# A change to a kernel

A Trainium2 kernel in raw Bass. Each change is traced through the code before it is run; then its result is given, and at the end why.

## The inputs

From the reference program:

~~~python
kernel_name = 'mk_conv_preact_d4_conv_nchw64_r2_d1e8b8'
~~~

The reference program's inputs, by name, type and shape:

~~~text
x: float32 [32, 32, 32, 32]
L0_conv_Wg: float32 [32, 8]
L0_conv_bg: float32 [8]
L0_conv_Wexp: float32 [8, 32, 32, 3, 3]
L0_conv_bexp: float32 [8, 32]
L1_conv_w_route: float32 [4, 32]
L1_conv_b_route: float32 [4]
L1_conv_w_experts: float32 [4, 32, 32, 3, 3]
L2_conv_codebook: float32 [512, 32]
L3_conv_w_grid: float32 [18, 32]
L3_conv_b_grid: float32 [18]
L3_conv_w_conv: float32 [32, 32, 3, 3]
~~~

## The kernel

This version passes the check below. Parts that the changes do not touch are left out, as marked.

~~~python
from contextlib import ExitStack
import numpy as np
import concourse.bass as bass
from concourse import mybir
ALU = mybir.AluOpType
ACT = mybir.ActivationFunctionType
AX = mybir.AxisListType
F32 = mybir.dt.float32
U32 = mybir.dt.uint32
B, C, H, W = 32, 32, 32, 32
PIX = H * W
IMG = 4
GROUPS = B // IMG
P = IMG * C
PS = 8
NV = H // PS + 1
PATCHES = NV * NV
WIN = PS + 2
G0 = NV * PS + 2
WROW = WIN * WIN
CUT = PS * WIN
E0 = 8
# ... lines 23 to 25 left out
TAPS = 9
# ... lines 27 to 29 left out
KC = NBLK // XB
XW = BLK + 1
SET = IMG
HALVES = 2
HELD = 4
TURNED = 3
DENSE = 3
STRUNG = HALVES * DENSE
FETCHED = TAPS - STRUNG
TENTS = 3
SPREADS = 4
# ... lines 41 to 48 left out
CODES = 512
# ... lines 50 to 55 left out
EXPERT = 3 * C * 3 * C
PICK = EXPERT // 2
ITEMS = PATCHES * IMG
SLICES = 3
XS = IMG * NV * CUT
# ... lines 61 to 72 stand in the diff
    ctx = ExitStack()
    with ctx:
        def sb(name, shape, dt=F32):
            return ctx.enter_context(nc.sbuf_tensor(name, shape, dt))
        def bank(name):
            return ctx.enter_context(nc.psum_tensor(name, [128, 512], F32))
        def sem(name):
            return ctx.enter_context(nc.semaphore(name))
        ident = sb("ident_sb", [128, 128])
        spread = sb("spread", [2 * E0, 2, C])
        ones = sb("ones_sb", [128, 128])
        rank = sb("rank_sb", [ITEMS, E0])
        grid = sb("grid_sb", [128, 2, TILES * TAPS])
        wg = sb("wg_sb", [C, E0])
        bg = sb("bg_sb", [ITEMS, E0])
# ... lines 88 to 90 left out
        cb2 = sb("cb2", [128, CODES])
        negone = sb("negone", [C, 1])
# ... lines 93 to 97 left out
        kept = sb("kept", [128, KEPT, PIX])
# ... lines 99 to 104 left out
        arena = sb("arena", [128, 2 * SLICE + IMG * KC * XW * 2 * C])
        slice0 = sb("slice0", [128, SLICE])
        slices = [slice0[:], arena[:, 0:SLICE], arena[:, SLICE:2 * SLICE]]
        xs0 = [a[0:3 * C, 0:XS].rearrange("p (i n s) -> p i n s", i=IMG, s=CUT) for a in slices]
        w0 = [a[0:3 * C, XS:].rearrange("p (n i d o) -> p n i d o", i=IMG, d=3, o=C) for a in slices]
        win = arena[:, 0:PATCHES * WROW].rearrange("p (n s) -> p n s", s=WROW)
        pairs = sb("pairs", [128, IMG, EIGHTH, 2, C])
        zrow = arena[0:96, PICK:PICK + ZCUTS * 128].rearrange("p (m n) -> p m n", m=ZCUTS)
        raw = arena[:, 2 * SLICE:].rearrange("p (k i n) -> p k i n", k=KC, i=IMG)
        wsum = sb("wsum", [128, PATCHES])
        feat = sb("feat", [ITEMS, C])
        feat_t = sb("feat_t", [C, ITEMS])
# ... lines 117 to 123 stand in the diff
        yc = yc_sb[:]
        yb = arena[:, SLICE:SLICE + NV * ROWN]
        xp1 = sb("xp1", [128, G1 * G1])
        sm1 = sb("sm1", [128, 4, IMG, E1])
# ... lines 128 to 132 left out
        code = sb("code", [128, HEAVY, IMG, 8], U32)
        words = sb("words", [128, HEAVY, IMG, C])
        q2 = arena[:, SLICE + NV * ROWN:SLICE + NV * ROWN + PIX]
        pos = sb("pos", [128, 2, IMG, TILES * TAPS])
        near = sb("near", [128, 2, IMG, TILES, STRUNG, XW])
        block = sb("block", [128, IMG * TILES, STRUNG])
        rowsum_sb = sb("rowsum", [128, G0, NV])
        rowsum = rowsum_sb[:]
        z = sb("z", [128, TILES, IMG, STRUNG])
        lent = sb("lent", [128, SPREADS * STRUNG * 128 + 2 * IMG * KC * XW * C])
        zs = lent[:, 0:SPREADS * STRUNG * 128].rearrange("p (u n) -> p u n", u=SPREADS)
# ... lines 144 to 147 left out
        place = sb("place", [128, IMG * TILES * FETCHED])
        corner = sb("corner", [128, 2, IMG * TILES * FETCHED], U32)
        fetched = sb("fetched", [128, FETCHES, FETCHED, CORNERS, C])
        weighted = sb("weighted", [128, TURNED, CORNERS, FETCHED, C])
# ... lines 152 to 161 stand in the diff
        cbsq = fin[0:C, 0:CODES]
        P0, P1, P2, P3, P4, P5, P6, PT = [bank(f"bank{n}") for n in range(8)]
# ... lines 164 to 169 stand in the diff
        win_dram = nc.dram_tensor("windows", [IMG, C * PATCHES, WROW], F32).ap()
        sum_dram = nc.dram_tensor("window_means", [IMG, C * PATCHES], F32).ap()
        y_dram = nc.dram_tensor("y_patches", [IMG, C * PATCHES, PS * PS], F32).ap()
        z_dram = [nc.dram_tensor(f"z_rows_{h}", [TILES * IMG, STRUNG * 128], F32).ap() for h in range(2)]
        pairs_dram = [nc.dram_tensor(f"row_pairs_{h}", [IMG * TY * TX, 2 * C], F32).ap() for h in range(2)]
        loaded = sem("loaded")
        loaded_later = sem("loaded_later")
        zeroed = sem("zeroed")
        sq_ready = sem("sq_ready")
        norms_ready = sem("norms_ready")
        x_loaded = [sem(f"x_loaded{n}") for n in range(KEPT)]
        var_ready = sem("var_ready")
        sd_ready = sem("sd_ready")
        win_ready = sem("win_ready")
        win_out = [sem(f"win_out{i}") for i in range(IMG)]
        sliced = [sem(f"sliced{n}") for n in range(SLICES)]
# ... lines 186 to 194 stand in the diff
        feat_turned = sem("feat_turned")
        feat_sb = sem("feat_sb")
        logit_ready = sem("logit_ready")
        diff_ready = sem("diff_ready")
        exp_ready = sem("exp_ready")
        route_ready = sem("route_ready")
        route_t = sem("route_t")
# ... lines 202 to 204 left out
        conv0_done = sem("conv0_done")
# ... lines 206 to 259 left out
        engines = ctx.enter_context(nc.Block())
# ... lines 261 to 276 left out
        def added_by_pool(J):
# ... lines 278 to 280 left out
            name = [name for name, (lo, hi) in PLACE.items() if lo <= reached < hi][0]
# ... lines 282 to 285 left out
        def by_pool(J):
            return POOL_SUMS[J + 1]
        def by_dve(J):
            return J + 1 - POOL_SUMS[J + 1]
# ... lines 290 to 295 stand in the diff
                return max(4 * g - 3, 0)
            return 4 * g + n + (1 if g < GROUPS - 1 else 0)
        @engines.sync
        def _(sp):
            for dst, src in (
                (ident[:], A["ident"]), (spread[:, 0, :], A["gate_of"]),
                (ones[:], A["ones"]), (rank[:], A["first_rank"]), (grid[:], A["grid"]),
                (bg[:], A["bg"].partition_broadcast(ITEMS)), (wg[:], A["Wg"]),
                (row_at[:], A["row_at"]), (column_at[:], A["column_at"].partition_broadcast(128)),
            ):
                sp.dma_start(dst, src).then_inc(loaded, 16)
            sp.wait_ge(zeroed, 1)
            sp.dma_start(spread[0:E0, 1, :], A["bexp"]).then_inc(loaded, 16)
            for i in range(IMG):
                r = slice(C * i, C * (i + 1))
                sp.dma_start(wgrid[r, 2 * TAPS * i:2 * TAPS * (i + 1)], A["w_grid"]).then_inc(loaded, 16)
            def store(b, h):
                sp.wait_ge(fin_ready, 2 * b + h + 1)
                sp.dma_start(A["out"][P * b:P * (b + 1), 512 * h:512 * (h + 1)],
                             fin[:, 512 * h:512 * (h + 1)]).then_inc(stored[h], 16)
            def spread_rows(N):
# ... lines 317 to 323 left out
                src = z_dram[b % 2]
                sp.dma_start(zs[:, N % SPREADS, :],
                             bass.AP(src.tensor, src.offset + STRUNG * 128 * n, [[0, 128], [1, STRUNG * 128]])
                             ).then_inc(spread_in[N % SPREADS], 16)
            def load_picture(b):
# ... lines 329 to 333 left out
                src = pairs_dram[b % 2]
                for q in range(XB):
                    for k in range(KC):
                        x = BLK * (XB * k + q) + 1
                        sp.dma_start(raw[H * q:H * (q + 1), k],
                                     bass.AP(src.tensor, src.offset + 2 * C * (IMG * TX + x),
                                             [[IMG * TX * 2 * C, H], [TX * 2 * C, IMG], [1, XW * 2 * C]])
                                     ).then_inc(picture_loaded[q], 16)
            def pair_top(b):
                dst = pairs_dram[b % 2]
                for i in range(IMG):
                    sp.dma_start(bass.AP(dst.tensor, dst.offset + 2 * C * (TX * i + 1) + C,
# ... lines 346 to 358 left out
                sp.wait_ge(wsum_ready, k + 1)
                sp.dma_start(sum_dram.rearrange("i (c n) -> (i c) n", c=C), wsum[:]).then_inc(wsum_out, 16)
            def features_in(k):
                sp.wait_ge(wsum_out, 16 * (k + 1))
# ... lines 363 to 372 stand in the diff
            def store_weights(k, h):
                sp.wait_ge(w_picked[h], 16 * k)
                sp.dma_start(w_dram[:, h, :], picked).then_inc(w_out, 16)
            def stack_rows(g):
                sp.wait_ge(xn1_ready, g + 1)
                for i in range(IMG):
# ... lines 379 to 394 stand in the diff
                    a = win_dram[i].rearrange("(p c) s -> c p s", c=C)[:, NV * v:NV * (v + 1)]
# ... lines 396 to 405 stand in the diff
                    for J in halves_at(g, name, first, end):
                        half(J)
                full = MOST * C // PATCHES
                def y_out_rows(part, rows, n0, n1):
# ... lines 410 to 418 left out
                        sp.wait_ge(y_out[i], 16 * (2 * g + part + 1))
                        sp.dma_start(yb[C * i + c0:C * i + c1, :],
                                     y_dram[i].rearrange("(c n) s -> c (n s)", c=C)[c0:c1]).then_inc(y_in, 16)
                at("row0", 0, 3)
# ... lines 423 to 432 stand in the diff
                y_out_rows(0, NV - 1, 0, MOST)
                if k:
                    features_in(k)
                y_in_rows(0, 0, full)
# ... lines 437 to 456 left out
                if k:
                    load_slice(k, 0)
                at("norm3")
                if k:
                    load_slice(k, 1)
# ... lines 462 to 465 left out
                at("near", 1)
                if g == 0:
                    for N in range(SPREADS + 1):
                        spread_rows(N)
# ... lines 470 to 477 stand in the diff
                half(J)
            store(GROUPS - 1, 1)
            for h in range(2):
                sp.wait_ge(stored[h], 16 * GROUPS)
        @engines.gpsimd
        def _(pool):
            pool.wait_ge(zeroed, 1)
            for i in range(IMG):
                r = slice(C * i, C * (i + 1))
                pool.dma_start(wroute[r, i, :], A["w_route"]).then_inc(loaded_later, 16)
            pool.dma_start(wmix[:], A["w_mix"]).then_inc(loaded_later, 16)
            pool.dma_start(broute[:], A["b_route"].partition_broadcast(128)).then_inc(loaded_later, 16)
            pool.dma_start(cb2[0:C, :], A["codebook_t"]).then_inc(loaded_later, 16)
            pool.dma_start(bgrid[:], A["b_grid"].partition_broadcast(128)).then_inc(loaded_later, 16)
            for r in range(3):
                pool.dma_start(wc[:, r, :], A["w_conv"][PARTK * r:PARTK * (r + 1), :]).then_inc(loaded_later, 16)
            def pick_weights(k, h):
                pool.wait_ge(expert_ready, k + 1)
                if h > 0:
                    pool.wait_ge(w_out, 16 * (2 * k - 1))
                if h == 0:
# ... lines 499 to 519 stand in the diff
                for x in (0, TX - 1):
                    pool.dma_start(bass.AP(dst.tensor, dst.offset + 2 * C * x,
                                           [[IMG * TX * 2 * C, TY], [TX * 2 * C, IMG], [1, 2 * C]]),
                                   fetched[0:TY, 0].rearrange("p k q c -> p (k q c)")[:, 0:IMG * 2 * C].rearrange(
                                       "p (i n) -> p i n", i=IMG)).then_inc(edges_out[h], 16)
                for y, a in ((0, 0), (TY - 1, 1)):
                    pool.dma_start(bass.AP(dst.tensor, dst.offset + 2 * C * (IMG * TX * y + 1) + C * a,
# ... lines 527 to 529 left out
            def fetch(N, k):
# ... lines 531 to 544 left out
                pool.indirect_dma_start(fetched[:, N % FETCHES, k].rearrange("p q c -> p (q c)"), None,
                                        pairs_dram[b % 2],
                                        bass.IndirectOffsetOnAxis(ap=corner[:, b % 2, at:at + 1], axis=0)
                                        ).then_inc(fetched_in[N % FETCHES], 16)
            def windows(k):
                pool.wait_ge(xn0_ready, k + 1)
                if k > 0:
                    pool.wait_ge(conv0_done, NV * k)
# ... lines 553 to 555 left out
                for v in range(NV):
                    a = grid0[:, PS * v:PS * v + WIN, :]
                    m = pool.tensor_copy(win[:, NV * v:NV * (v + 1), :].rearrange("p n (r q) -> p n r q", q=WIN),
                                         bass.AP(a.tensor, a.offset, [a.ap[0], [PS, NV], [G0, WIN], [1, WIN]]))
                m.then_inc(win_ready, 1)
            def look_up(g, t, i):
# ... lines 562 to 565 left out
                pool.indirect_dma_start(words[:, T % HEAVY, i, :], None, A["codebook"],
                                        bass.IndirectOffsetOnAxis(ap=code[:, T % HEAVY, i, 0:1], axis=0)
                                        ).then_inc(words_in[T % HEAVY], 16)
            def subtract(g):
# ... lines 570 to 572 left out
                shape = [128, IMG * TILES, STRUNG, XW]
                e = near[:, g % 2].rearrange("p i t d x -> p (i t) d x")
                v = pos[:, 0].rearrange("p i (t k) -> p (i t) k", k=TAPS)[:, :, 0:STRUNG].unsqueeze(3)
# ... lines 576 to 578 left out
            def add_columns(J):
                N, d = divmod(J, HALVES)
                y = strip[:, J % HELD]
# ... lines 582 to 590 left out
            def half(J):
                N, d = divmod(J, HALVES)
                if d == 1:
                    fetch(N + FETCHES, 0)
                if J > 0 and added_by_pool(J - 1):
                    add_columns(J - 1)
                if d == 1:
# ... lines 598 to 605 stand in the diff
                k = g + 1 if g + 1 < GROUPS else None
                def at(name, first=0, end=None):
                    for J in halves_at(g, name, first, end):
                        half(J)
# ... lines 610 to 638 left out
        def _(act):
            def load_x(k):
                if k >= KEPT:
                    act.wait_ge(fin_ready, 2 * (k - KEPT + 1))
                act.dma_start(kept[:, k % KEPT, :], A["x"][P * k:P * (k + 1), :]).then_inc(x_loaded[k % KEPT], 16)
# ... lines 644 to 646 left out
            def copy_result(k):
# ... lines 648 to 651 left out
                act.copy(fin[:, 128 * t:128 * (t + 1)], PO).then_inc(result_sb, 1)
            def copy_samples(N):
                act.wait_ge(samp_turned, N + 1)
                act.copy(samp_t[:, N % SET], PT[0:PARTK, 0:384].rearrange("p (r n) -> p r n", r=3)).then_inc(samp_sb, 1)
            def make_tent(N, piece):
# ... lines 657 to 662 left out
                if piece < KC:
                    w = tent[:, N % TENTS].rearrange("p c d n -> p c (d n)")
                    act.activation(w[:, piece], zs[:, N % SPREADS, :], ACT.Abs, bias=row_at[:, piece:piece + 1])
                else:
                    act.drain()
                    w = tent[:, N % TENTS].rearrange("p c d n -> p (c d n)")
                    act.activation(w, w, ACT.Relu, bias=1.0, scale=-1.0).then_inc(tent_ready, 1)
            def order_picture(b, i):
# ... lines 671 to 677 left out
                act.copy(picture[:, b % 2, i].rearrange("p k (c x) -> p k c x", c=C),
                         raw[:, :, i].rearrange("p k (x y c) -> p k y c x", x=XW, y=2)[:, :, 0]).then_inc(picture_ready, 1)
            def half(J):
# ... lines 681 to 685 left out
                if d == 0 and N % GROUP_TILES >= GROUP_TILES - IMG:
                    order_picture(N // GROUP_TILES + 1, N % GROUP_TILES - GROUP_TILES + IMG)
                if d == 0:
                    make_tent(N + 2, 0)
# ... lines 690 to 711 stand in the diff
            def front(g):
                k = g + 1 if g + 1 < GROUPS else None
                def at(name, first=0, end=None):
                    for J in halves_at(g, name, first, end):
                        half(J)
                if k and k >= KEPT:
                    load_x(k)
# ... lines 719 to 737 left out
                def stage(t, i):
# ... lines 739 to 741 left out
                    act.copy(xs2[2 * C * (i % 2):2 * C * (i % 2) + C, i // 2, :], xn2[C * i:C * (i + 1), 128 * t:128 * (t + 1)]).then_inc(staged2, 1)
# ... lines 743 to 757 left out
                for m in range(FLATS):
                    act.wait_ge(cells_t, FLATS * g + m + 1)
                    n = slice(4 * (m % 2), 4 * (m % 2) + 4)
                    act.copy(pairs[:, :, n, m // 2], CELLS[m % 2][:, :].rearrange("p (n i c) -> p i n c", n=4, i=IMG)
# ... lines 762 to 767 left out
                dst = pairs_dram[g % 2]
                for r in range(4):
                    act.dma_start(bass.AP(dst.tensor, dst.offset + 2 * C * (IMG * TX + EIGHTH * r + 1),
# ... lines 771 to 775 left out
                act.copy(zrow, P0[0:96, 0:ZCUTS * 128].rearrange("p (m n) -> p m n", m=ZCUTS)).then_inc(rows_sb, 1)
# ... lines 777 to 785 left out
                at("near", 1)
                if g == 0:
                    for i in range(IMG):
                        order_picture(0, i)
# ... lines 790 to 807 stand in the diff
                half(J)
            copy_samples(ALL - 2)
            copy_samples(ALL - 1)
            copy_result(ALL // SET - 1)
        @engines.vector
        def _(dve):
            def x_of(g):
                return kept[:, g % KEPT, :]
            def stat(src, h):
                dve.bn_stats(stats[:, h, :], src[:, h * 512:(h + 1) * 512])
            def norm(g, n, src, dst):
                for h in range(2):
                    if n == 0 or (n > 1 and h > 0):
                        stat(src, h)
# ... lines 822 to 834 left out
                return dve.tensor_scalar(dst, src if len(dst.shape) == 2 else src.rearrange("p (h w) -> p h w", w=W),
# ... lines 836 to 843 left out
            def prepare():
                for t in (xp1[:], xs2[:], cb2[C:2 * C, :], cb2[2 * C:, :], xn2_sb[:, PIX:]):
                    dve.memset(t, 0.0)
                dve.drain()
                for h in range(2):
                    dve.memset(xs2[2 * C * h + C:2 * C * h + C + 1, :, :], 1.0)
                dve.memset(negone[:], -1.0)
                dve.wait_ge(loaded_later, LOADS_LATER)
                g = grid[:].rearrange("p a (t k) -> p a t k", k=TAPS)
# ... lines 853 to 860 stand in the diff
            def half(J):
                N, d = divmod(J, HALVES)
                b, n = divmod(N, GROUP_TILES)
                t, i = divmod(n, IMG)
# ... lines 865 to 867 left out
                if J >= HELD:
                    if added_by_pool(J - HELD):
                        dve.wait_ge(summed, by_pool(J - HELD))
                    elif all(added_by_pool(j) for j in range(J - HELD + 1, J)):
                        dve.drain()
                y = strip[:, J % HELD].rearrange("p (d c) x -> p d c x", d=DENSE)
# ... lines 874 to 884 left out
                if not added_by_pool(J):
# ... lines 886 to 888 left out
                    dve.tensor_reduce(samp[:, N % TURNED, PARTK * d:PARTK * (d + 1)], strip[:, J % HELD], AX.X, ALU.add
# ... lines 890 to 894 left out
            def corners(g, at):
# ... lines 896 to 905 left out
                for i in range(IMG):
                    n = slice(TILES * FETCHED * i, TILES * FETCHED * (i + 1))
# ... lines 908 to 916 left out
            def add_x(b, h):
                dve.wait_ge(result_sb, TILES * b + 4 * (h + 1))
                c = slice(512 * h, 512 * (h + 1))
                dve.tensor_tensor(fin[:, c], fin[:, c], x_of(b)[:, c], ALU.add).then_inc(fin_ready, 1)
            grid0 = xp0[:].rearrange("p (h w) -> p h w", w=G0)
            def normalise(k):
                dve.wait_ge(x_loaded[k % KEPT], 16 * (k // KEPT + 1))
# ... lines 924 to 926 left out
            def features(k):
                dve.drain()
                a = xp0[:]
                dve.tensor_reduce(rowsum, bass.AP(a.tensor, a.offset, [a.ap[0], [G0, G0], [PS, NV], [1, WIN]]),
# ... lines 931 to 933 left out
                dve.tensor_reduce(wsum[:].rearrange("p (v h) -> p v h", h=NV),
                                  bass.AP(a.tensor, a.offset, [a.ap[0], [PS * NV, NV], [1, NV], [NV, WIN]]),
                                  AX.X, ALU.add)
                dve.drain()
                dve.tensor_scalar(wsum[:], wsum[:], 1.0 / (WIN * WIN), None, ALU.mult).then_inc(wsum_ready, 1)
            def copy_features(k):
                dve.wait_ge(feat_turned, k + 1)
                dve.tensor_copy(feat_t[:], P4[0:C, 128:128 + ITEMS]).then_inc(feat_sb, 1)
            def route(k):
                dve.wait_ge(logit_ready, k + 1)
                dve.tensor_tensor(lg[:, 0], P4[0:ITEMS, 0:E0], bg[:], ALU.add)
                dve.drain()
                dve.tensor_reduce(mx[:, 0:1], lg[:, 0], AX.X, ALU.max)
                dve.drain()
                dve.tensor_scalar(lg[:, 1], lg[:, 0], mx[:, 0:1], None, ALU.subtract).then_inc(diff_ready, 1)
                dve.scalar_tensor_tensor(out=lg[:, 3], in0=lg[:, 0], scalar=mx[:, 0:1], in1=rank[:],
                                         op0=ALU.is_equal, op1=ALU.mult)
# ... lines 951 to 960 stand in the diff
                    m = dve.tensor_scalar(expert[:, h:h + 1], mx[:, 1:2], -2.0, float(2 * E0 + h), ALU.mult, ALU.add)
                m.then_inc(expert_ready, 1)
                dve.tensor_scalar(lg[:, 4], lg[:, 3], mx[:, 1:2], None, ALU.is_equal)
            def gates(k):
# ... lines 965 to 970 left out
            def copy_route(k):
                dve.wait_ge(route_t, k + 1)
                dve.tensor_copy(rt_t[:].rearrange("p n i -> p (n i)"), P4[0:2 * E0, 256:256 + ITEMS]).then_inc(route_t_sb, 1)
            def copy_gates(k):
                dve.wait_ge(gate_done, k + 1)
                dve.tensor_copy(gb[:].rearrange("p a n -> p (a n)"), P4[:, 384:384 + 2 * PATCHES]).then_inc(gate_ready, 1)
            def front(g):
# ... lines 978 to 982 left out
                def gate(v):
                    dve.wait_ge(conv0_done, NV * g + v + 1)
                    y = yc[:, v * ROWN:(v + 1) * ROWN].rearrange("p (n s) -> p n s", s=PS * PS)
                    n = slice(NV * v, NV * (v + 1))
# ... lines 987 to 1028 left out
                dve.tensor_tensor(sm1[:, 1], P0[:, 0:IMG * E1].rearrange("p (i e) -> p i e", e=E1),
# ... lines 1030 to 1076 left out
                def residual(h):
                    c = slice(512 * h, 512 * (h + 1))
                    dve.wait_ge(q_done, TILES * g + 4 * (h + 1))
                    dve.tensor_tensor(q2[:, c], P4[:, :], xn2[:, c], ALU.subtract).then_inc(q_read, 1)
# ... lines 1081 to 1107 left out
                for h in range(2):
                    for a in range(2):
                        src = PP[h][:, 0:ht * IMG * 2 * TAPS].rearrange(
                            "p (t i k a) -> p a i t k", t=ht, i=IMG, a=2)[:, a]
                        dst = pos[:, a].rearrange("p i (t k) -> p i t k", k=TAPS)[:, :, ht * h:ht * (h + 1), :]
                        at_grid = grid[:, a].rearrange("p (t k) -> p t k", k=TAPS)[:, ht * h:ht * (h + 1)].unsqueeze(1)
                        dve.tensor_tensor(dst, src, at_grid.broadcast_to([128, IMG, ht, TAPS]), ALU.add).then_inc(off_read, 1)
# ... lines 1115 to 1120 left out
                px = every[:, 0, :, 0:STRUNG]
                py = every[:, 1, :, 0:STRUNG]
# ... lines 1123 to 1135 left out
                dve.tensor_tensor(z[:].rearrange("p t i d -> p i t d"), u.rearrange("p (i t) d -> p i t d", i=IMG),
                                  py.rearrange("p (i t) d -> p i t d", i=IMG), ALU.add).then_inc(rows_ready, 1)
                at("rows")
                corners(g, every[:, :, :, STRUNG:TAPS])
# ... lines 1140 to 1152 stand in the diff
                half(J)
            add_x(GROUPS - 1, 1)
        @engines.tensor
        def _(pe):
# ... lines 1157 to 1165 left out
            def turn_samples(N):
# ... lines 1167 to 1173 left out
                for r in range(HALVES):
                    pe.transpose(PT[0:PARTK, 128 * r:128 * (r + 1)], samp[:, N % TURNED, PARTK * r:PARTK * (r + 1)],
                                 ident[:])
                for q in range(CORNERS):
                    m = pe.matmul(PT[0:PARTK, 256:384], weighted[:, N % TURNED, q].rearrange("p k c -> p (k c)"), ident[:],
                                  start=(q == 0), stop=(q == CORNERS - 1), is_transpose=True)
                m.then_inc(samp_turned, 1)
            def strips(N, d):
# ... lines 1182 to 1187 left out
                for e in range(DENSE):
                    for c in range(KC):
                        m = pe.matmul(STRIPS[j % 3][:, XW * C * e:XW * C * (e + 1)],
                                      tent[:, N % TENTS, c, DENSE * d + e], picture[:, b % 2, i, c],
# ... lines 1192 to 1200 left out
            def features(k):
                pe.wait_ge(feat_loaded, 16 * (k + 1))
                if k == 0:
                    pe.wait_ge(loaded, LOADS)
# ... lines 1205 to 1210 stand in the diff
            def turn_route(k):
                pe.wait_ge(route_ready, k + 1)
                pe.transpose(P4[0:2 * E0, 256:256 + ITEMS], lg[:, 4:6].rearrange("p a e -> p (a e)"),
                             ident[0:ITEMS, 0:ITEMS]).then_inc(route_t, 1)
            def spread_gates(k):
                pe.wait_ge(route_t_sb, k + 1)
                for a in range(2):
                    for i in range(IMG):
                        m = pe.matmul(P4[C * i:C * (i + 1), 384 + PATCHES * a:384 + PATCHES * (a + 1)], spread[:, a, :],
                                      rt_t[:, :, i], start=True, stop=True)
                m.then_inc(gate_done, 1)
            def front(g):
                k = g + 1 if g + 1 < GROUPS else None
# ... lines 1224 to 1232 stand in the diff
                        pe.wait_ge(conv0_read, NV * g + v - 1)
# ... lines 1234 to 1243 stand in the diff
                    at(f"row{v}")
                conv(NV - 1)
                at("y")
                if k:
                    features(k)
                at("features")
# ... lines 1250 to 1258 stand in the diff
                if g > 0:
                    pe.wait_ge(cells_sb, FLATS * g)
                grid1 = xs1.rearrange("p i (h w) -> p i h w", w=G1)
                for h in range(2):
                    for dx in range(3):
                        for i in range(IMG):
                            m = pe.matmul(PP[h][C * i:C * (i + 1), :], mix[:, i, C * dx:C * (dx + 1)],
                                          grid1[:, i, H // 2 * h:H // 2 * (h + 1), dx:dx + W],
                                          start=(dx == 0), stop=(dx == 2))
                    m.then_inc(conv1_done, 1)
# ... lines 1269 to 1274 stand in the diff
                    pe.wait_ge(staged2, n + 1)
                    if n >= 2:
                        pe.wait_ge(score_read, n - 1)
                    half = slice(2 * C * (i % 2), 2 * C * (i % 2 + 1))
                    pe.matmul(SCORES[n % 2][:, :], xs2[half, i // 2, :], cb2[half, :], start=True, stop=True
                              ).then_inc(score_done, 1)
                def turn_words(t):
# ... lines 1282 to 1287 left out
                    pe.transpose(P4[:, 128 * (t % 4):128 * (t % 4 + 1)],
                                 words[:, T % HEAVY].rearrange("p i c -> p (i c)"), ident[:]).then_inc(q_done, 1)
                for t in range(TILES):
                    for i in range(IMG):
# ... lines 1292 to 1297 stand in the diff
                        if i == 1 and t == 0 and k:
                            turn_route(k)
                        if i == 1 and t == 1 and k:
                            spread_gates(k)
# ... lines 1302 to 1309 stand in the diff
                    n = IMG * 2 * TAPS
                    m = pe.matmul(PP[t // ht][:, n * (t % ht):n * (t % ht + 1)],
                                  xn2[:, 128 * t:128 * (t + 1)], wgrid[:], start=True, stop=True)
                m.then_inc(off_done, 1)
                for f in range(FLATS):
# ... lines 1315 to 1318 left out
                    for n in range(4):
                        first = W * (f // 2) + 4 * (f % 2) + n
                        m = pe.transpose(CELLS[f % 2][:, 128 * n:128 * (n + 1)],
                                         xn2_sb[:, first:first + EIGHTH * 127 + 1:EIGHTH], ident[:])
# ... lines 1323 to 1326 left out
                for m in range(ZCUTS):
                    last = pe.transpose(P0[0:96, 128 * m:128 * (m + 1)], zt[:, 96 * m:96 * (m + 1)], ident[:])
                last.then_inc(rows_turned, 1)
                at("near")
            features(0)
# ... lines 1332 to 1339 stand in the diff
                half(J)
            turn_samples(ALL - 2)
            turn_samples(ALL - 1)
            convolve(ALL // SET - 1)
LOADS = 16 * (10 + IMG)
LOADS_LATER = 16 * (IMG + 4 + 3)
def constants():
    f = np.float32
    gate = np.zeros((2 * E0, C), f)
    gate[E0:] = 1
# ... lines 1350 to 1358 left out
    return {
        "ident": np.eye(128, dtype=f),
        "gate_of": gate,
        "ones": np.ones((128, 128), f),
        "first_rank": np.tile(np.arange(E0, 0, -1, dtype=f), (ITEMS, 1)),
        "grid": grid.reshape(128, 2, TILES * TAPS),
# ... lines 1365 to 1368 left out
def kernel(**inputs):
    import concourse.bacc as bacc
    from concourse.bass_utils import run_bass_kernel_spmd
    a = {k: np.asarray(v) for k, v in inputs.items()}
    arrays = {
        "x": a["x"].reshape(B * C, PIX),
# ... lines 1375 to 1380 stand in the diff
        "w_mix": a["L1_conv_w_experts"].transpose(3, 2, 0, 4, 1).reshape(3 * C, E1, 3 * C),
        "codebook": a["L2_conv_codebook"],
        "codebook_t": a["L2_conv_codebook"].T,
        "w_grid": a["L3_conv_w_grid"].T,
        "b_grid": a["L3_conv_b_grid"],
        "w_conv": a["L3_conv_w_conv"].transpose(2, 3, 1, 0).reshape(TC, C),
    }
    arrays.update(constants())
    arrays = {f"in_{k}": np.ascontiguousarray(v) for k, v in arrays.items()}
    nc = bacc.Bacc("TRN2", target_bir_lowering=False, num_devices=1)
    aps = {k: nc.dram_tensor(f"in_{k}", arrays[f"in_{k}"].shape, mybir.dt.from_np(arrays[f"in_{k}"].dtype),
                             kind="ExternalInput").ap() for k in INPUTS}
# ... lines 1393 to 1395 left out
    return r.results[0]["out"].reshape(B, C, H, W)
~~~

## The check

Each version is built for the chip and then run in the instruction-level simulator with its race detector on. The run must end, and the outputs must be finite and agree with the reference within bounds. A version can fail by a data race, a semaphore race, a deadlock, NaN or inf, wrong values, a read of memory that it has not written, or a refusal by the build. The simulator fills memory that was never written with NaN and refuses most reads of bytes that still belong to an earlier tile.

## Change 1, to the kernel above

~~~diff
--- before.py
+++ after.py
@@ -61,12 +61,14 @@
 SLICE = XS + IMG * NV * 3 * C
 KEPT = 4
 SLICED = 16 * (3 * IMG + 1)
+STEPS = 8
+PIECE = C // STEPS
 GROUP_TILES = 32
 SCORE_HALVES = 20
 WHOLE = float(3 << 22)
 FAR = 35.0
 MIDDLE = FAR * (NBLK - 1) / 2 + (H + 1) / 2
-INPUTS = ["x", "Wg", "bg", "Wexp", "bexp", "w_route", "b_route", "w_mix", "codebook", "codebook_t",
+INPUTS = ["x", "Wg", "bg", "Wexp", "Wexp_t", "bexp", "w_route", "b_route", "w_mix", "codebook", "codebook_t",
           "w_grid", "b_grid", "w_conv", "ident", "gate_of", "ones",
           "first_rank", "grid", "row_at", "column_at"]
 def build(nc, A):
@@ -117,7 +119,7 @@
         lg = sb("lg", [ITEMS, 6, E0])
         mx = sb("mx", [ITEMS, 4])
         expert = sb("expert", [ITEMS, 2], U32)
-        first_expert = sb("first_expert", [IMG * NV, NV, 2], U32)
+        hot = sb("hot", [2 * C + E0, ITEMS])
         rt_t = sb("rt_t", [2 * E0, PATCHES, IMG])
         gb = sb("gb", [128, 2, PATCHES])
         yc_sb = sb("yc", [128, NV * ROWN])
@@ -152,10 +154,14 @@
         tent = sb("tent", [128, TENTS, KC, STRUNG, 128])
         xs1 = arena[0:3 * C, 2560:2560 + IMG * H * G1].rearrange("p (i n) -> p i n", i=IMG)
         picked = arena[0:ITEMS, 0:PICK]
-        first_picked = [tent[:].rearrange("p u c d n -> p (u c d n)")[0:ITEMS, 0:PICK],
-                        lent[0:ITEMS, STRUNG * 128:STRUNG * 128 + PICK]]
+        every_expert = tent[:].rearrange("p u c d n -> p (u c d n)")[:, 0:C * 3 * C]
         picture = lent[:, SPREADS * STRUNG * 128:].rearrange("p (h i k n) -> p h i k n", h=2, i=IMG, k=KC)
         strip = sb("strip", [128, HELD, DENSE * C, XW])
+        first_xs = xs0 + [lent[0:3 * C, XS * n:XS * (n + 1)].rearrange("p (i n s) -> p i n s", i=IMG, s=CUT)
+                          for n in range(NV - SLICES)]
+        first_w = w0 + [a.rearrange("p (n i d o) -> p n i d o", i=IMG, d=3, o=C)
+                        for a in (lent[0:3 * C, 2 * XS:2 * XS + SLICE - XS],
+                                  strip[0:3 * C].rearrange("p u c x -> p (u c x)"))]
         samp = sb("samp", [128, TURNED, HALVES * PARTK])
         samp_t = sb("samp_t", [PARTK, SET, 3, 128])
         fin = sb("fin", [128, PIX])
@@ -164,6 +170,7 @@
         PO = P2[:, 0:128]
         PP = [P0, P1, P2, P3, P4]
         STRIPS = [P3, P5, P6]
+        DRAWN = [[P0, P1, P2], [P3, P5, P6]]
         SCORES = [P0, P1]
         CELLS = [P4, P1]
         w_dram = nc.dram_tensor("picked_weights", [ITEMS, 2, PICK], F32).ap()
@@ -186,9 +193,12 @@
         expert_ready = sem("expert_ready")
         w_picked = [sem(f"w_picked{h}") for h in range(2)]
         w_out = sem("w_out")
-        first_named = sem("first_named")
+        experts_in = sem("experts_in")
+        hot_ready = sem("hot_ready")
+        drawn = sem("drawn")
+        drawn_dve = sem("drawn_dve")
+        drawn_act = sem("drawn_act")
         first_in = [sem(f"first_in{v}") for v in range(NV)]
-        first_out = [sem(f"first_out{v}") for v in range(NV)]
         wsum_ready = sem("wsum_ready")
         wsum_out = sem("wsum_out")
         feat_loaded = sem("feat_loaded")
@@ -290,6 +300,22 @@
         def beside_score(t, i):
             n = IMG * t + i
             return SCORE_HALVES * n // (IMG * TILES), SCORE_HALVES * (n + 1) // (IMG * TILES)
+        def drawn_by_act(j, d):
+            return d == 2 or (d == 1 and j % 2 == 1)
+        def drawn_through(j, by_act):
+            return sum(drawn_by_act(n, d) == by_act for n in range(j + 1) for d in range(3))
+        def draw(j, d, v):
+            src = DRAWN[j % 2][d][0:3 * C, 0:PIECE * ITEMS].rearrange("p (o n) -> p n o", o=PIECE)
+            o = slice(PIECE * j, PIECE * (j + 1))
+            items = IMG * NV
+            if v == 1:
+                src = src[:, items:3 * items].rearrange("p (s n) o -> p s n o", s=2)
+                dst = arena[0:3 * C, 0:2 * SLICE].rearrange("p (s n) -> p s n", s=2)[:, :, XS:].rearrange(
+                    "p s (n d o) -> p s n d o", d=3, o=C)[:, :, :, d, o]
+            else:
+                src = src[:, items * v:items * (v + 1)]
+                dst = first_w[v].rearrange("p n i d o -> p (n i) d o")[:, :, d, o]
+            return dst, src
         MOST = (NV - 1) * NV
         def root_at(g, n):
             if n == 0:
@@ -363,10 +389,13 @@
                 sp.dma_start(feat[:], sum_dram.rearrange("i (n c) -> n i c", c=C)).then_inc(feat_loaded, 16)
             def windows(k):
                 sp.wait_ge(win_ready, k + 1)
-                if k > 0:
-                    sp.wait_ge(sliced[0], SLICED * 2 * k)
-                    sp.wait_ge(sliced[1], SLICED * 2 * k)
-                    sp.wait_ge(sliced[2], SLICED * k)
+                if k == 1:
+                    for v in range(NV):
+                        sp.wait_ge(first_in[v], 16 * 3 * IMG)
+                elif k > 1:
+                    sp.wait_ge(sliced[0], SLICED * 2 * (k - 1))
+                    sp.wait_ge(sliced[1], SLICED * 2 * (k - 1))
+                    sp.wait_ge(sliced[2], SLICED * (k - 1))
                 for i in range(IMG):
                     sp.dma_start(win_dram[i].rearrange("(c n) s -> c (n s)", c=C),
                                  win[C * i:C * (i + 1)].rearrange("p n s -> p (n s)")).then_inc(win_out[i], 16)
@@ -379,16 +408,23 @@
                     for dy in range(3):
                         sp.dma_start(xs1[C * dy:C * (dy + 1), i], xp1[C * i:C * (i + 1), G1 * dy:G1 * (dy + H)]
                                      ).then_inc(stacked[i // 2], 16)
+            def load_first(v):
+                for i in range(IMG):
+                    if v == 0:
+                        sp.wait_ge(win_out[i], 16)
+                    a = win_dram[i].rearrange("(p c) s -> c p s", c=C)[:, NV * v:NV * (v + 1)]
+                    for dy in range(3):
+                        sp.dma_start(first_xs[v][C * dy:C * (dy + 1), i], a[:, :, dy * WIN:dy * WIN + CUT]
+                                     ).then_inc(first_in[v], 16)
             def load_slice(k, v):
                 if v >= SLICES:
                     sp.wait_ge(conv0_done, NV * k + v - SLICES + 1)
                 elif v == 0:
                     for i in range(IMG):
                         sp.wait_ge(win_out[i], 16 * (k + 1))
-                    if k > 0:
-                        sp.wait_ge(w_out, 16 * 2 * k)
-                        sp.wait_ge(conv0_done, NV * k - 1)
-                elif v == 2 and k > 0:
+                    sp.wait_ge(w_out, 16 * 2 * k)
+                    sp.wait_ge(conv0_done, NV * k - 1)
+                elif v == 2:
                     sp.wait_ge(rows_out, 16 * k)
                 s = v % SLICES
                 for i in range(IMG):
@@ -396,10 +432,9 @@
                     for dy in range(3):
                         sp.dma_start(xs0[s][C * dy:C * (dy + 1), i], a[:, :, dy * WIN:dy * WIN + CUT]
                                      ).then_inc(sliced[s], 16)
-                if k > 0:
-                    sp.dma_start(w0[s].rearrange("p n i d o -> p (n i) (d o)"),
-                                 w_dram[IMG * NV * v:IMG * NV * (v + 1)].rearrange("n h (p w) -> (h p) n w", w=3 * C)
-                                 ).then_inc(sliced[s], 16)
+                sp.dma_start(w0[s].rearrange("p n i d o -> p (n i) (d o)"),
+                             w_dram[IMG * NV * v:IMG * NV * (v + 1)].rearrange("n h (p w) -> (h p) n w", w=3 * C)
+                             ).then_inc(sliced[s], 16)
             def front(g):
                 k = g + 1 if g + 1 < GROUPS else None
                 def at(name, first=0, end=None):
@@ -423,10 +458,11 @@
                 if g > 0:
                     load_slice(g, 2)
                 at("row0", 3)
-                load_slice(g, SLICES)
+                if g > 0:
+                    load_slice(g, SLICES)
                 for v in range(1, NV - 1):
                     at(f"row{v}")
-                    if v + SLICES < NV:
+                    if g > 0 and v + SLICES < NV:
                         load_slice(g, v + SLICES)
                     if v == 2 and k:
                         features_out(k)
@@ -470,8 +506,8 @@
             features_out(0)
             features_in(0)
             windows(0)
-            for v in range(SLICES):
-                load_slice(0, v)
+            for v in range(NV):
+                load_first(v)
             for g in range(GROUPS):
                 front(g)
             for J in range(LEFT, HALVES * ALL):
@@ -499,21 +535,12 @@
                     pool.wait_ge(conv1_done, 2 * k)
                     for i in range(IMG):
                         pool.wait_ge(win_out[i], 16 * (k + 1))
-                    pool.wait_ge(sliced[0], SLICED * 2 * k)
-                    pool.wait_ge(sliced[1], SLICED * 2 * k)
-                    pool.wait_ge(sliced[2], SLICED * k)
+                    if k > 1:
+                        pool.wait_ge(sliced[0], SLICED * 2 * (k - 1))
+                        pool.wait_ge(sliced[1], SLICED * 2 * (k - 1))
+                        pool.wait_ge(sliced[2], SLICED * (k - 1))
                 pool.indirect_dma_start(picked, None, A["Wexp"],
                                         bass.IndirectOffsetOnAxis(ap=expert[:, h:h + 1], axis=0)).then_inc(w_picked[h], 16)
-            def pick_first(v):
-                n = slice(IMG * NV * v, IMG * NV * (v + 1))
-                if v == 0:
-                    pool.wait_ge(expert_ready, 1)
-                else:
-                    pool.wait_ge(first_named, 16 * (NV - 1))
-                for h in range(2):
-                    at = expert[0:IMG * NV, h:h + 1] if v == 0 else first_expert[:, v, h:h + 1]
-                    pool.indirect_dma_start(first_picked[h][n], None, A["Wexp"],
-                                            bass.IndirectOffsetOnAxis(ap=at, axis=0)).then_inc(first_in[v], 16)
             grid0 = xp0[:].rearrange("p (h w) -> p h w", w=G0)
             def clear_edges(h):
                 dst = pairs_dram[h]
@@ -598,8 +625,6 @@
                     fetch(N + FETCHES, 1)
                     fetch(N + FETCHES, 2)
             windows(0)
-            for v in range(NV):
-                pick_first(v)
             for h in range(2):
                 clear_edges(h)
             for g in range(GROUPS):
@@ -690,22 +715,16 @@
                     make_tent(N + 2, 1)
                 else:
                     make_tent(N + 2, 2)
-            def store_first(v):
-                n = slice(IMG * NV * v, IMG * NV * (v + 1))
-                act.wait_ge(first_in[v], 16 * 2)
-                for h in range(2):
-                    act.dma_start(w_dram[n, h, :], first_picked[h][n]).then_inc(first_out[v], 16)
-            def load_first(v):
-                s = v % SLICES
-                if v == 1:
-                    for i in range(IMG):
-                        act.wait_ge(win_out[i], 16)
-                if v >= SLICES:
-                    act.wait_ge(conv0_done, v - SLICES + 1)
-                act.wait_ge(first_out[v], 16 * 2)
-                act.dma_start(w0[s].rearrange("p n i d o -> p (n i) (d o)"),
-                              w_dram[IMG * NV * v:IMG * NV * (v + 1)].rearrange("n h (p w) -> (h p) n w", w=3 * C)
-                              ).then_inc(sliced[s], 16)
+            def draw_first():
+                for i in range(IMG):
+                    act.wait_ge(win_out[i], 16)
+                for j in range(STEPS):
+                    act.wait_ge(drawn, j + 1)
+                    for d in range(3):
+                        if drawn_by_act(j, d):
+                            for v in (0, 1, 3, 4):
+                                m = act.copy(*draw(j, d, v))
+                            m.then_inc(drawn_act, 1)
             def route(k):
                 act.wait_ge(diff_ready, k + 1)
                 act.activation(lg[:, 2], lg[:, 1], ACT.Exp).then_inc(exp_ready, 1)
@@ -790,18 +809,14 @@
                     for N in range(2):
                         for piece in range(KC + 1):
                             make_tent(N, piece)
-            for k in range(KEPT):
+            load_x(0)
+            for d in range(3):
+                act.dma_start(every_expert[C * d:C * d + E0], A["Wexp_t"][:, d]).then_inc(experts_in, 16)
+            for k in range(1, KEPT):
                 load_x(k)
             root(0, 0)
             route(0)
-            act.wait_ge(expert_ready, 1)
-            for v in range(1, NV):
-                act.dma_start(first_expert[:, v], expert[IMG * NV * v:IMG * NV * (v + 1)]).then_inc(first_named, 16)
-            for v in range(NV):
-                store_first(v)
-                if v > 0:
-                    load_first(v - 1)
-            load_first(NV - 1)
+            draw_first()
             for g in range(GROUPS):
                 front(g)
             for J in range(LEFT, HALVES * ALL):
@@ -853,8 +868,19 @@
                 bias = bgrid[:].rearrange("p (k a) -> p a k", a=2).unsqueeze(2)
                 dve.tensor_tensor(g, g, bias.broadcast_to([128, 2, TILES, TAPS]), ALU.add)
                 dve.tensor_tensor(cbsq, cb2[0:C, :], cb2[0:C, :], ALU.mult).then_inc(sq_ready, 1)
+            def draw_first():
+                for i in range(IMG):
+                    dve.wait_ge(win_out[i], 16)
+                for j in range(STEPS):
+                    dve.wait_ge(drawn, j + 1)
+                    for d in range(3):
+                        if not drawn_by_act(j, d):
+                            for v in (0, 1, 3, 4):
+                                m = dve.tensor_copy(*draw(j, d, v))
+                            m.then_inc(drawn_dve, 1)
+            def add_norms():
                 dve.wait_ge(norms_ready, 1)
-                dve.tensor_copy(cb2[C:C + 1, :], P5[C:C + 1, :])
+                dve.tensor_copy(cb2[C:C + 1, :], PT[C:C + 1, :])
                 dve.tensor_scalar(cb2[0:C, :], cb2[0:C, :], 2.0, None, ALU.mult)
                 dve.drain()
                 dve.tensor_copy(cb2[2 * C:4 * C, :], cb2[0:2 * C, :])
@@ -951,10 +977,7 @@
                 dve.drain()
                 dve.tensor_reduce(mx[:, 1:2], lg[:, 3], AX.X, ALU.max)
                 dve.drain()
-                if k == 1:
-                    for v in range(NV):
-                        dve.wait_ge(first_in[v], 16 * 2)
-                elif k > 1:
+                if k > 1:
                     for h in range(2):
                         dve.wait_ge(w_picked[h], 16 * (k - 1))
                 for h in range(2):
@@ -1140,13 +1163,19 @@
                 at("near")
             normalise(0)
             features(0)
+            prepare()
             dve.wait_ge(loaded, LOADS)
             copy_features(0)
             route(0)
             gates(0)
+            dve.wait_ge(route_t, 1)
+            for d in range(3):
+                m = dve.tensor_copy(hot[C * d:C * d + E0, :], P4[0:E0, 256:256 + ITEMS])
+            m.then_inc(hot_ready, 1)
             copy_route(0)
             copy_gates(0)
-            prepare()
+            draw_first()
+            add_norms()
             for g in range(GROUPS):
                 front(g)
             for J in range(LEFT, HALVES * ALL):
@@ -1205,6 +1234,20 @@
                 else:
                     pe.wait_ge(cells_sb, FLATS * (k - 1))
                 pe.transpose(P4[0:C, 128:128 + ITEMS], feat[:], ident[0:ITEMS, 0:ITEMS]).then_inc(feat_turned, 1)
+            def draw_weights():
+                pe.wait_ge(experts_in, 16 * 3)
+                pe.wait_ge(hot_ready, 1)
+                for j in range(STEPS):
+                    if j >= 2:
+                        pe.wait_ge(drawn_dve, drawn_through(j - 2, False))
+                        pe.wait_ge(drawn_act, drawn_through(j - 2, True))
+                    for u in range(PIECE):
+                        for d in range(3):
+                            r = slice(C * d, C * d + E0)
+                            o = 3 * C * (PIECE * j + u)
+                            m = pe.matmul(DRAWN[j % 2][d][0:3 * C, ITEMS * u:ITEMS * (u + 1)],
+                                          every_expert[r, o:o + 3 * C], hot[r, :], start=True, stop=True)
+                    m.then_inc(drawn, 1)
             def weigh_features(k):
                 pe.wait_ge(feat_sb, k + 1)
                 pe.matmul(P4[0:ITEMS, 0:E0], feat_t[:], wg[:], start=True, stop=True).then_inc(logit_ready, 1)
@@ -1224,9 +1267,18 @@
                 def at(name, first=0, end=None):
                     for J in halves_at(g, name, first, end):
                         half(J)
+                def keep_running(n):
+                    if g == 0:
+                        for _ in range(n):
+                            pe.matmul(P6[:, 0:128], ident[:], ident[:], start=True, stop=True)
                 def conv(v):
                     s = v % SLICES
-                    pe.wait_ge(sliced[s], SLICED * ((g if s == 2 else 2 * g + v // SLICES) + 1))
+                    if g == 0:
+                        pe.wait_ge(first_in[v], 16 * 3 * IMG)
+                        xs, w = first_xs[v], first_w[v]
+                    else:
+                        pe.wait_ge(sliced[s], SLICED * ((g - 1 if s == 2 else 2 * (g - 1) + v // SLICES) + 1))
+                        xs, w = xs0[s], w0[s]
                     if v < 2 and g > 0:
                         pe.wait_ge(rows_sb, g)
                     if NV * g + v >= 2:
@@ -1234,10 +1286,10 @@
                     for n in range(NV):
                         for dx in range(3):
                             for i in range(IMG):
-                                a = xs0[s][:, i, n, dx:CUT]
+                                a = xs[:, i, n, dx:CUT]
                                 a = bass.AP(a.tensor, a.offset, [a.ap[0], [WIN, PS], [1, PS]])
                                 m = pe.matmul(PP[v % 2][C * i:C * (i + 1), PS * PS * n:PS * PS * (n + 1)],
-                                              w0[s][:, n, i, dx, :], a, start=(dx == 0), stop=(dx == 2))
+                                              w[:, n, i, dx, :], a, start=(dx == 0), stop=(dx == 2))
                     m.then_inc(conv0_done, 1)
                 for v in range(NV - 1):
                     conv(v)
@@ -1250,9 +1302,11 @@
                 if k:
                     weigh_features(k)
                 at("pool")
+                keep_running(60)
                 pe.wait_ge(pooled, g + 1)
                 pe.matmul(P0[:, 0:IMG * E1], ones[:], sm1[:, 3].rearrange("p i e -> p (i e)"), start=True, stop=True).then_inc(rlog_ready, 1)
                 at("mix")
+                keep_running(35)
                 pe.wait_ge(bd_ready, g + 1)
                 for n in range(2):
                     pe.wait_ge(stacked[n], 16 * 6 * (g + 1))
@@ -1269,6 +1323,7 @@
                     if h == 0:
                         at("conv1")
                 at("norm2")
+                keep_running(8)
                 pe.wait_ge(x2_ready, 2 * (g + 1))
                 def scores(t, i):
                     n = IMG * (TILES * g + t) + i
@@ -1292,6 +1347,7 @@
                         if i % 2 == 0:
                             scores(t, i)
                             scores(t, i + 1)
+                            keep_running(6)
                         at("scores", *beside_score(t, i))
                         if i == 0 and t > 1:
                             turn_words(t - 2)
@@ -1302,8 +1358,10 @@
                 turn_words(TILES - 2)
                 at("spell")
                 at("pick")
+                keep_running(12)
                 turn_words(TILES - 1)
                 at("norm3")
+                keep_running(18)
                 pe.wait_ge(xn3_ready, g + 1)
                 ht = TILES // 2
                 for t in range(TILES):
@@ -1332,8 +1390,11 @@
             weigh_features(0)
             turn_route(0)
             spread_gates(0)
+            draw_weights()
             pe.wait_ge(sq_ready, 1)
-            pe.matmul(P5[C:C + 1, :], negone[:], cbsq, start=True, stop=True).then_inc(norms_ready, 1)
+            pe.matmul(PT[C:C + 1, :], negone[:], cbsq, start=True, stop=True).then_inc(norms_ready, 1)
+            pe.wait_ge(drawn_dve, drawn_through(STEPS - 1, False))
+            pe.wait_ge(drawn_act, drawn_through(STEPS - 1, True))
             for g in range(GROUPS):
                 front(g)
             for J in range(LEFT, HALVES * ALL):
@@ -1375,6 +1436,7 @@
         "Wg": a["L0_conv_Wg"],
         "bg": a["L0_conv_bg"],
         "Wexp": a["L0_conv_Wexp"].transpose(0, 3, 2, 4, 1).reshape(2 * E0, PICK),
+        "Wexp_t": a["L0_conv_Wexp"].transpose(0, 4, 1, 3, 2).reshape(E0, 3, C * 3 * C),
         "bexp": a["L0_conv_bexp"],
         "w_route": a["L1_conv_w_route"].T,
         "b_route": a["L1_conv_b_route"],
~~~

### Trace

1. The diff in order.
- Constants: `STEPS = 8`, `PIECE = 4`; `Wexp_t` joins `INPUTS`.
- `hot` [72, ITEMS] replaces `first_expert`. `every_expert` is a view of `tent`. `first_xs` and `first_w` are views of `slice0`, `arena`, `lent`, `strip`. `DRAWN` names banks P0 to P2 and P3, P5, P6.
- New semaphores `experts_in`, `hot_ready`, `drawn`, `drawn_dve`, `drawn_act`; `first_named` and `first_out` go. Helpers `drawn_by_act`, `drawn_through`, `draw` are added.
- Sync: `windows` has new thresholds, with group 0 apart, `load_first(v)` is new, and `load_slice` loses its `k > 0` guards.
- Pool: `pick_first` goes, and the `sliced` waits now hold only for `k > 1`.
- Scalar: `draw_first` replaces `store_first`/`load_first`; the expert table is loaded after `load_x(0)`.
- Vector: `draw_first` and `add_norms` are new, the `first_in` wait in `route` goes, `hot` is copied, and `prepare()` moves up.
- Tensor: `draw_weights`, `keep_running` into P6, norms into PT, `conv` with group-0 operands. Host: `Wexp_t`.

2. Do the borrowed views fit? XS = 4·5·80 = 1600 and SLICE = 1600 + 1920 = 3520. `lent` needs 3200 + 1920 = 5120 columns. `raw` puts 32·XB rows on 128 partitions, and the rearrange of `strip` into `(n i d o)` needs 4·96·XW = 1920, so XW = 5. With KC = 2, `lent` holds 3072 + 2560 = 5632. `tent` holds 3·2·6·128 = 4608 against 3072. The lines defining BLK are left out; these values are consistent with the printed uses.

3. Is the weight layout right? `Wexp` with (0,3,2,4,1) is [e, dy, ci, dx, o]. `Wexp_t` with (0,4,1,3,2) is [e, dx, o, dy, ci], so column 96·o + (dy, ci) of tap d is what `o = 3 * C * (PIECE * j + u)` reads. j = 0, u = 0 starts at 0; j = 4 starts at 1536; j = 7, u = 3 starts at 2976 and ends at 3072. The output is [96, 100], four of them in 400 of 512 columns. `draw` copies o = 4j to 4j+3 for items 0–19, 20–59, 60–79, 80–99. For v == 1 the destination is `arena` at slice offsets 0 and 3520, which are slices 1 and 2. Correct.

4. Is `hot` the one-hot row? `turn_route` puts `lg[:, 4]` on P4 rows 0–7 and `lg[:, 5]` on rows 8–15. The ranks 8..1 single out the first maximum, and -2·8 + 16 = 0 agrees with expert 0. The three copies precede `copy_route`, whose increment holds `spread_gates` off P4, so PE writes do not meet these reads.

5. Do the draws collide in a bank? The row group is set by d, and each d has its own bank, so in the draws different row tiles never share one; the Trainium skill's PSUM page says that different row tiles are not able to access the same PSUM bank at the same time. One engine reads each bank: for j even DVE takes d = 0, 1 and ACT d = 2; for j odd DVE takes d = 0 and ACT the rest. At j = 2 PE waits for `drawn_dve` 2 and `drawn_act` 1; at j = 7 it waits for the sums through j = 5, 9 and 9. After j = 7 it waits for 12 and 12 before `front(0)`. Copies are counted once per (j, d), on the last of four. Closed.

6. Are arena reads of `win` finished before the draws? Both `draw_first` bodies wait `win_out[i]` 16 for all i. `load_first(0)` waits the same before the window loads. `conv(v)` in group 0 waits `first_in[v]` 192 = 16·12, and twelve DMAs increment it. For g = 1, `sliced[0]` must reach SLICED·1 and, for v = 3, SLICED·2; for g = 7, v = 3, SLICED·14. The increments start in group 1, so these agree.

7. Does removing Pool's `sliced` wait at k = 1 expose `picked`? Its `conv1_done` wait follows PE's five convolutions of group 0, each behind its own `first_in[v]`. That closes it.

8. Do the PT norms and P6 dummies hurt? `add_norms` reads PT before any DVE `half`, and sample turns require DVE samples. P6 dummies follow the last draw reads, all on PE, and nobody reads them.

9. `prepare()` moved. Vector now runs `normalise(0)`, `features(0)`, `prepare()`, then `dve.wait_ge(loaded, LOADS)`. Before, that wait stood ahead of `prepare()`. What in `prepare` needs `loaded`? Its wait is `dve.wait_ge(loaded_later, LOADS_LATER)`, which covers `wroute`, `wmix`, `broute`, `cb2`, `bgrid`, `wc`. Next come `g = grid[:]...` and `dve.tensor_tensor(g, g, bias..., ALU.add)`. `grid` is not in that list: Sync loads it with `(grid[:], A["grid"])` and `.then_inc(loaded, 16)`.

10. Could another path carry the order? The numbering of the printed lines leaves no gap inside `prepare` before this add. Pool's loads wait only for `zeroed`, which Sync also awaits before its `spread` load, so `zeroed` cannot depend on full `loaded`. `normalise(0)` prints a wait on `x_loaded`, fed by the ACT queue. PE's wait on `loaded` sits in `features(0)`, whose result DVE takes only in `copy_features(0)`, after `prepare`. ACT's `root` body and parts of `norm` are left out, but no printed line there touches `loaded`. The skill's DMA page states that only the completion semaphore shows the data has landed, and that nothing orders DMAs across engines. So the DMA write of `grid` and the DVE read and write of it stand unordered.

11. Does `prepare` touch other `loaded` data? `negone`, `xs2`, `xp1`, `cb2` and `cbsq` are not in that group, so `grid` is the one.

12. Deadlock is not seen: `loaded_later` needs only `zeroed`, and `draw_first` needs `drawn`, whose inputs precede it. The arithmetic of the draws holds. What remains is the unordered `grid` access, present on every schedule for a happens-before detector even if the bytes usually land in time. The forecast is a data race, with some doubt left by the omitted bodies.

Verdict before the run: it fails with a data race (chance of passing: 14 in 100).

### Result

The version failed with a data race.

~~~text
RaceCondition: Single-core race (core 0)
READ(grid_sb) without proper synchronization with prior op WRITE(grid_sb) that updates loaded to 80, but this READ only waited on loaded >= 0. The prior op is SDMA packets on HWDGE queue of SP (qSPDynamicHW) engines 0,1,2,3,4,5,6,7,8,9,10,11,12,13,14,15 (#4 on engine 0).
Prior Instruction I-56 :  SP DMACopy out=[dt.float32@grid_sb_set:[[144, 128], [1, 144]]] in=[dt.float32@in_grid_set:[[144, 128], [1, 144]]] queue=qSPDynamicHW mode=Copy oob_is_err=True cce_op=AluOpType.bypass single_packet=False ant_dge_precooked=True  update:S[loaded]+=16
Current Instruction I-9537 : DVE TensorTensor wait:S[loaded_later]>=176 out=[dt.float32@grid_sb_set:[[144, 128], [1, 144]]] in=[dt.float32@grid_sb_set:[[144, 128], [1, 144]], dt.float32@bgrid_set:[[18, 128], [1, 2], [0, 8], [2, 9]]] op=AluOpType.add 
~~~

## Trying a fix

Steps 9 and 10 found this fault: Vector's add in `prepare` (I-9537) waits only for `loaded_later` at 176, while I-56 writes `grid_sb` and takes `loaded` to 80. The moved `prepare()` needs the full `LOADS` of 224 ahead of it, so the existing wait moves up.

~~~diff
--- before.py
+++ after.py
@@ -1164,6 +1164,6 @@
             normalise(0)
             features(0)
+            dve.wait_ge(loaded, LOADS)
             prepare()
-            dve.wait_ge(loaded, LOADS)
             copy_features(0)
             route(0)
~~~

The wait for all fourteen loads now precedes the add on the same engine, so the write of `grid` is ordered before it. No cycle should arise: in the passing kernel the same wait also stood before `prepare()`, so `zeroed` cannot come from that body. The remaining risk is a second fault that the early stop hid, such as a borrowed view of `tent`, `lent` or `strip` meeting an access in a left-out line. A pass is more likely. Chance of passing: 77 in 100.

The patched version passed the check.

The run confirms that the early wait closes the `grid` fault and that the check finds no second fault or deadlock behind it; the patched version was not run on a chip. This is a cure that keeps the whole change. It gives up only the overlap of the memsets at the head of `prepare` with Sync's loads. The wait could instead stand inside `prepare`, just before the add.

## Why change 1 failed

The deciding rule comes from the Trainium skill's DMA page: only the full count of a DMA's completion semaphore shows that its data has landed, and here Pool's loads, which come from another queue and are not ordered after the load of `grid`, prove nothing about it. Before the change `prepare()` ran after the `loaded` wait, which protected the add.

A chip is exposed too: if the load of `grid` lands after the add, the bias is lost. How often timing would hide that is not run.

The trace in hindsight. The forecast was right. Step 9 decided it by matching `grid` to `loaded` and the add's wait to `loaded_later`; step 10 closed the other routes, and the message settles the doubt it left over `root` and `norm`. Step 2 rests on inferred BLK values. In step 6, `load_first(0)` takes the `win_out` waits one image at a time, between its loads; that is safe, since those first loads write only `slice0`. The patched version keeps the draws, the norms in PT, the dummies in P6 and Pool's thinner waits, so the check finds nothing wrong with them.

To carry over. When a block of setup work is moved above a semaphore wait, list every DMA-loaded buffer the block touches and match each to the semaphore its load increments; a wait on a second load semaphore covers only its own loads and what is ordered before them.
